# A change to a kernel

A Trainium2 kernel in raw Bass. Each change is traced through the code before it is run; then its result is given, and at the end why.

## The inputs

The reference program's inputs, by name, type and shape:

~~~text
x: float32 [16, 128, 512]
ctx_2048: float32 [16, 128, 512]
L0_attn_Wq: float32 [512, 512]
L0_attn_Wk: float32 [512, 128]
L0_attn_Wv: float32 [512, 128]
L0_attn_Wo: float32 [512, 512]
L0_attn_b_out: float32 [512]
L0_xattn_Wq: float32 [128, 128]
L0_xattn_bq: float32 [128]
L0_xattn_Wk: float32 [128, 128]
L0_xattn_bk: float32 [128]
L0_xattn_Wv: float32 [128, 128]
L0_xattn_bv: float32 [128]
L0_xattn_Wo: float32 [128, 128]
L0_xattn_bo: float32 [128]
L0_ffn_ln1_w: float32 [512]
L0_ffn_ln2_w: float32 [512]
L0_ffn_Wq: float32 [512, 512]
L0_ffn_Wk: float32 [512, 512]
L0_ffn_Wv: float32 [512, 512]
L0_ffn_Wo: float32 [512, 512]
L0_ffn_A: float32 [512, 16]
L0_ffn_B: float32 [16, 2048]
L0_ffn_W_in_base: float32 [2048, 512]
L0_ffn_W_up_base: float32 [2048, 512]
L0_ffn_W_down: float32 [512, 2048]
L1_attn_Wq: float32 [512, 512]
L1_attn_Wk: float32 [512, 512]
L1_attn_Wv: float32 [512, 512]
L1_attn_Wo: float32 [512, 512]
L1_attn_gamma: float32 [32]
L1_attn_beta: float32 [32]
L1_ffn_router_w: float32 [64, 512]
L1_ffn_router_bias: float32 [64]
L1_ffn_gate_w: float32 [64, 128, 512]
L1_ffn_up_w: float32 [64, 128, 512]
L1_ffn_down_w: float32 [64, 512, 128]
L1_ffn_sh_gate_w: float32 [2, 512, 512]
L1_ffn_sh_up_w: float32 [2, 512, 512]
L1_ffn_sh_down_w: float32 [2, 512, 512]
~~~

## The kernel

This version passes the check below. Parts that the changes do not touch are left out, as marked.

~~~python
import math
import concourse.bass as bass
from concourse import mybir
from contextlib import ExitStack
F32 = mybir.dt.float32
BF16 = mybir.dt.bfloat16
F32R = mybir.dt.float32r
U32 = mybir.dt.uint32
ACT = mybir.ActivationFunctionType
ALU = mybir.AluOpType
AX = mybir.AxisListType
P = 128
B = 16
D = 512
# ... lines 15 to 39 left out
    def sb(self, name, shape, dt=F32):
        return self.ctx.enter_context(self.nc.sbuf_tensor(name, shape, dt))
    def ps(self, name, shape, dt=F32):
        return self.ctx.enter_context(self.nc.psum_tensor(name, shape, dt))
    def sb_at(self, name, shape, dt, offset):
        return self.nc.alloc_sbuf_tensor_at(name, shape, dt, offset=FIRST_BYTE + offset)
# ... lines 46 to 57 left out
def cross_attention(nc, tag, H, x_in, q_stack, k_stack, v_rows, x_out, half_d, dt, wo_d=None, bo_d=None, place=None, earlier=None, follow=None):
    C = P // H
    L = 512
# ... lines 61 to 63 left out
    RING = 8
# ... lines 65 to 80 left out
    BANKS = 3
# ... lines 82 to 88 left out
    with Phase(nc) as ph:
        sem, sb = ph.sem, ph.sb
# ... lines 91 to 95 left out
        s1_ps, st_ps, o_ps = ph.ps_shared([(f"{tag}_s1", [P, 2, 2, L]), (f"{tag}_st", [P, BANKS, L]), (f"{tag}_o", [P, L])])
# ... lines 97 to 107 left out
        m_ld = [sem(f"{tag}_m_ld{i}") for i in range(2)]
# ... lines 109 to 159 left out
        def scores(pe, it, j, tt, i, pair=None):
# ... lines 161 to 174 left out
        def row_max(dve, it, j, tt, i, pair=None):
# ... lines 176 to 268 left out
            def split(self, pool):
                split_max(pool, 0, 0)
                place_v(pool, 0, 0)
                for j in range(1, AHEAD - 1):
                    split_max(pool, 0, j)
        tail = earlier(Head())
        begin = tail.begin if tail else AHEAD * 2 * KT
        def attend(lead):
# ... lines 277 to 283 left out
            o_norm = sb(f"{tag}_o_norm", [P, L])
# ... lines 285 to 296 left out
            with block:
# ... lines 298 to 352 left out
                def _(pe):
# ... lines 354 to 374 left out
                    def values(it, j, st, part):
# ... lines 376 to 383 left out
                        for i in range(2):
                            for half in range(2):
                                h = half * 2 + i
                                mm = nc.tensor.matmul(o_ps[32 * h:32 * h + 32, queries],
# ... lines 388 to 391 left out
                                                      skip_group_check=True)
                        if part == 1:
                            mm.then_inc(av_done, 1)
                    def project(b, bank, exps):
                        pe.wait_ge(const_ld, 16 * NCONST)
                        pe.wait_ge(o_normed, b + 1)
                        pe.wait_ge(exp_done, exps)
                        nc.tensor.matmul(st_ps[:, bank, :], wo[:, :], o_norm[:, :], start=True, stop=True
                                         ).then_inc(proj_full, 1)
# ... lines 401 to 653 left out
HEADS, HD = 16, 32
DK = D // P
NJ = P // HD
# ... lines 657 to 664 left out
def before(b, n):
    return not isinstance(b, int) or b + n < B
# ... lines 667 to 672 stand in the diff
    BLOCKS = 2 * DK
    with Phase(nc) as ph:
        sem, sb = ph.sem, ph.sb
        LEAD, STACKS, V_RAW = 130560, 65536, 84480
        lead_end = LEAD
        def lead_sb(name, shape, dt=F32):
            nonlocal lead_end
            tensor = ph.sb_at(f"{tag}_{name}", shape, dt, lead_end)
            lead_end += -(-math.prod(shape[1:]) * 4 // 32) * 32
# ... lines 682 to 689 stand in the diff
        ln_w = lead_sb("ln_w", [P, 2, DK])
        minus_half = lead_sb("minus_half", [P, 1])
        first_stats = lead_sb("first_stats", [P, 4, 6])
        first_mv = lead_sb("first_mv", [P, 4, 2])
        first_mean = lead_sb("first_mean", [P, 4])
# ... lines 695 to 701 stand in the diff
        k_t = ph.sb_at(f"{tag}_k_t", [P, 2, DK, N], F32, 3 * STACKS // 4)
        x1 = ph.sb_at(f"{tag}_x1", [P, 2, DK, P], F32, V_RAW)
        proj_ps, sc_ps, o_ps, misc_ps = ph.ps_shared([(f"{tag}_proj", [P, 2, D]), (f"{tag}_sc", [P, NJ, D]),
# ... lines 705 to 707 left out
        first_step, first_mean_done, first_rstd_done, halves_set, ident_ld = [sem(f"{tag}_{n}") for n in (
            "first_step first_mean_done first_rstd_done halves_set ident_ld").split()]
        mask_ld = sem(f"{tag}_mask_ld")
        w_ld = [sem(f"{tag}_w_ld{i}") for i in range(4)]
        x_ld = [sem(f"{tag}_x_ld{i}") for i in range(4)]
        h_stored = [sem(f"{tag}_h_stored{i}") for i in range(2)]
# ... lines 714 to 723 stand in the diff
            return m[:, :].rearrange("p (o s) -> p o s", o=1).to_broadcast([P, n, P])
        def second_bank(n):
            return (sc_ps[:, 0, :], sc_ps[:, 1, :], sc_ps[:, 2, :], o_ps[:, :])[n - 4]
        def tokens(n):
            return slice(n % 4 * P, (n % 4 + 1) * P)
# ... lines 729 to 745 left out
        def project(pe, k, bank):
            g, which, f = k // BLOCKS, k % BLOCKS // DK, k % DK
            if k % BLOCKS == 0:
                pe.wait_ge(x1_hi_done, 4 * (g + 1))
                pe.wait_ge(x1_lo_done, 4 * (g + 1))
            if g == 0 and f == 0:
                pe.wait_ge(w_hi_done, which + 1)
                pe.wait_ge(w_lo_done, which + 1)
            for t, (w, a) in enumerate(((w_hi, x1_hi), (w_lo, x1_hi), (w_hi, x1_lo))):
                for dk in range(DK):
                    mm = nc.tensor.matmul(proj_ps[:, bank, :], w[:, which, dk, f * P:(f + 1) * P],
                                          a[:, g % 2, dk, :], start=(t == 0 and dk == 0),
                                          stop=(t == 2 and dk == DK - 1))
            mm.then_inc(qk_full, 1)
# ... lines 760 to 788 left out
        class Lead:
# ... lines 790 to 820 left out
            def products(self, pe):
                pe.wait_ge(h_done, 2)
                for k in range(5):
                    if k >= 2:
                        pe.wait_ge(qk_done, k - 1)
                    project(pe, k, k % 2)
            def more_products(self, pe):
                for n in range(4, 8):
                    pe.wait_ge(rms_done, n + 1)
                    for dk in range(DK):
# ... lines 831 to 839 stand in the diff
                        mm = nc.tensor.matmul(misc_ps[:, f * R:(f + 1) * R], w_raw[:, 1, dk, f * P:(f + 1) * P],
# ... lines 841 to 853 stand in the diff
                                        ).then_inc(first_rstd_done, 1)
# ... lines 855 to 858 left out
            def first_weights(self, dve, which):
                dve.wait_ge(w_ld[which], 16)
                nc.vector.tensor_copy(w_hi[:, which, :, :], w_raw[:, which % 2, :, :]).then_inc(w_hi_done, 1)
                weights_lo(dve, which)
# ... lines 863 to 884 left out
            def first_tile(self, dve, n):
                take_x(dve, n, turn_ps[:, n, :] if n < 4 else second_bank(n))
                dve.wait_ge(x1_done, n + 1)
                nc.vector.tensor_copy(x1_hi[:, n // 4, :, tokens(n)], x1[:, n % 2, :, :]).then_inc(x1_hi_done, 1)
                x1_low(dve, n)
            def vector_unit(self, dve, j):
                if j == 5:
                    self.statistics(dve, 0)
                    self.scale(dve, 0)
                    self.first_weights(dve, 0)
# ... lines 895 to 898 left out
                if j == 7:
                    self.first_tile(dve, 2)
                    self.first_tile(dve, 3)
# ... lines 902 to 912 stand in the diff
            squares = sb(f"{tag}_squares", [P, D])
            x_rms = sb(f"{tag}_x_rms", [P, 2, D])
# ... lines 915 to 934 stand in the diff
                def _(sp):
                    def send_max(b):
                        sp.wait_ge(m_step, 5 * (b + 1))
                        for p in range(3):
                            sp.dma_start(m_row[p:P:HD, b % 2, :], m_parts[:, p, :]).then_inc(m_ld, 16)
                    def store_mod(b):
                        sp.wait_ge(mod_done, b + 1)
                        sp.dma_start(mod_out[b, :, :], mod[:, b % 2, :]).then_inc(mod_stored[b % 2], 16)
# ... lines 943 to 969 left out
                def _(pe):
# ... lines 971 to 977 left out
                    def project_first(c):
# ... lines 979 to 982 left out
                        else:
                            pe.wait_ge(v_done, max(c - 4, 1))
                        project(pe, 2 * c, 0)
                    def project_second(c):
                        if c >= B:
                            return
                        if c + 3 < B:
                            pe.wait_ge(h_done, c + 4)
                        else:
                            pe.wait_ge(qk_done, 2 * c)
                        project(pe, 2 * c + 1, 1)
                    def project_v(n):
                        c = n + 4
                        if n == 0:
                            pe.wait_ge(qk_done, BLOCKS - 1)
                        elif c < B:
                            pe.wait_ge(qk_done, 2 * c + 1)
# ... lines 1000 to 1011 stand in the diff
                            pe.wait_ge(qk_done, BLOCKS * (b // 4 + 1))
                        if b == 0:
                            pe.wait_ge(mask_ld, 16 * NMASK)
                            pe.wait_ge(h_done, 8)
                        if b == 0:
                            for j in range(NJ):
                                nc.tensor.matmul(sc_ps[:, j, :].rearrange("p (i s) -> p i s", i=DK), ident_bf[:, :],
                                                 bcast(mask), start=True, stop=False, skip_group_check=True)
                        else:
                            pe.wait_ge(mask_seeded, 2 * b)
                        for f in range(DK):
                            for j in range(NJ):
                                r = slice(HD * j, HD * j + HD)
                                mm = nc.tensor.matmul(sc_ps[:, j, f * P:(f + 1) * P], q_t[r, b // 4 % 2, f, tokens(b)],
                                                      k_t[r, b // 4 % 2, f, tokens(b)], start=False, stop=(f == DK - 1),
                                                      skip_group_check=True)
# ... lines 1028 to 1032 left out
                    def scores_t(b):
# ... lines 1034 to 1036 left out
                        pe.wait_ge(mask_t_seeded, b + 1)
                        for f in range(DK):
                            for j in range(NJ):
                                r = slice(HD * j, HD * j + HD)
                                nc.tensor.matmul(sc_ps[:, j, f * P:(f + 1) * P], k_t[r, b // 4 % 2, f, tokens(b)],
                                                 q_t[r, b // 4 % 2, f, tokens(b)], start=False, stop=False,
                                                 skip_group_check=True)
                        pe.wait_ge(m_ld, 48 * (b + 1))
                        for j in range(NJ):
                            nc.tensor.matmul(sc_ps[:, j, :], ones_bf[HD * j:HD * j + 3, :], m_row[HD * j:HD * j + 3, b % 2, :],
                                             start=False, stop=True, skip_group_check=True).then_inc(st_full, 1)
                    def values(b):
                        pe.wait_ge(v_done, b + 1)
# ... lines 1050 to 1073 stand in the diff
                    project_first(4)
# ... lines 1075 to 1082 stand in the diff
                        project_first(c)
                        if b >= 11:
                            pe.wait_ge(v_done, b + 1)
# ... lines 1086 to 1092 left out
                        if b >= 11:
                            pe.wait_ge(qk_done, 2 * B)
# ... lines 1095 to 1106 left out
                def _(act):
                    def norm(n):
# ... lines 1109 to 1116 left out
                        nc.scalar.activation(x_rms[:, n % 2, :], x[:, n % 4, :], ACT.Copy, scale=rstd[:, 0:1]
                                             ).then_inc(rms_done, 1)
                    def x1_high(n):
                        act.wait_ge(x1_done, n + 1)
# ... lines 1121 to 1131 stand in the diff
                            act.wait_ge(sums_full, b - 1)
                        nc.scalar.activation(probs[:, b % 2, j, :, :].rearrange("p f t -> p (f t)"), sc_ps[:, j, :],
                                             ACT.Exp).then_inc(exp_done, 1)
                    def tanh(b):
                        act.wait_ge(mod_full, b + 1)
                        if b >= 2:
                            act.wait_ge(mod_stored[b % 2], b // 2 * 16)
                        nc.scalar.activation(mod[:, b % 2, :], misc_ps[0:R, 0:P], ACT.Tanh).then_inc(mod_done, 1)
                    def seed_mask(b, pair):
                        act.wait_ge(exp_done, (b - 1) * NJ + 2 * pair + 2)
                        nc.scalar.activation(sc_ps[:, 2 * pair:2 * pair + 2, :].rearrange("p j (i s) -> p (j i) s", s=P),
                                             bcast(mask, 2 * DK), ACT.Copy).then_inc(mask_seeded, 1)
                    def seed_mask_t(b):
                        act.wait_ge(max_done, (b + 1) * NJ)
# ... lines 1146 to 1152 stand in the diff
                    take_qk(act, 9)
                    norm(9)
                    x1_high(8)
                    for b in range(B):
                        c = b + AHEAD
                        for j in range(NJ):
# ... lines 1159 to 1169 left out
                            take_qk(act, 2 * c + 1)
                        if b + 1 < B:
# ... lines 1172 to 1178 stand in the diff
                        if c + 4 < B:
                            x1_high(c + 4)
# ... lines 1181 to 1188 stand in the diff
                            dve.wait_ge(rstd_done, n - 8)
                        nc.vector.tensor_scalar(mean_eps[:, :], sumsq[:, :], 1.0 / D, RMS_EPS, ALU.mult, ALU.add
                                                ).then_inc(mean_done, 1)
                    def row_max(b):
                        if b >= 2:
                            dve.wait_ge(mT_full, b - 1)
                        for j in range(NJ):
                            dve.wait_ge(s1_full, b * NJ + j + 1)
# ... lines 1197 to 1199 left out
                    def split_max(b):
                        dve.wait_ge(mT_full, b + 1)
                        if b > 0:
                            dve.wait_ge(m_ld, 48 * b)
                        nc.vector.tensor_scalar(m_neg[:, :], sc_ps[0:HEADS, 0, 0:P], -1.0, None, ALU.mult).then_inc(m_step, 1)
# ... lines 1205 to 1207 left out
                        nc.vector.tensor_tensor(m_rest[:, :], m_neg[:, :], m_parts[:, 0, :], ALU.subtract).then_inc(m_step, 1)
# ... lines 1209 to 1211 left out
                        nc.vector.tensor_tensor(m_parts[:, 2, :], m_rest[:, :], m_parts[:, 1, :], ALU.subtract
                                                ).then_inc(m_step, 1)
                    def normalize(b):
# ... lines 1215 to 1230 stand in the diff
                    for b in range(B):
                        c = b + AHEAD
                        lead.vector_first(dve, b)
                        if b + 1 < B:
# ... lines 1235 to 1240 stand in the diff
                        lead.vector_last(dve, b)
                        if c + 5 < B:
                            mean(c + 5)
                        if c + 4 < B:
# ... lines 1245 to 1250 stand in the diff
                        if n > 8:
# ... lines 1252 to 1256 left out
def grouped_attention(nc, tag, x_in, x_t_in, x_out, wq_d, wk_d, wv_d, wo_d, bo_d, cos_d, sin_d, parity_d,
                      ident_d, half_d, ident_bf_d, mask_d, mask_t_d, ctx_in, next_w, next_bias_d, next_v_bias_d, next_cos_d,
                      next_sin_d, q_stack, k_stack, v_rows, head):
    KV, C, I = 8, 16, 4
    N = 4 * P
    BLOCKS = I + 1
# ... lines 1263 to 1268 left out
    with Phase(nc) as ph:
        sem, sb = ph.sem, ph.sb
        w_raw = sb(f"{tag}_w_raw", [P, DK, N + P])
        w_hi = sb(f"{tag}_w_hi", [P, DK, N + P], F32R)
        w_lo = sb(f"{tag}_w_lo", [P, DK, N + P], F32R)
# ... lines 1274 to 1281 left out
        probs = sb(f"{tag}_probs", [P, 2, 4, N])
        m_row = sb(f"{tag}_m_row", [P, 2, N], F32R)
        ident = sb(f"{tag}_ident", [P, P])
# ... lines 1285 to 1297 left out
        v_pad = sb(f"{tag}_v_pad", [P, 2, 4, KV, 32])
        maxes = sb(f"{tag}_maxes", [P, 2, KV * I])
        m_parts = sb(f"{tag}_m_parts", [KV * I, 2, P], F32R)
        recip = sb(f"{tag}_recip", [P, N])
        o_norm = sb(f"{tag}_o_norm", [P, N])
# ... lines 1303 to 1310 left out
        next_wq, next_wk, next_wv = [sb(f"{tag}_next_w{n}", [P, P]) for n in "qkv"]
# ... lines 1312 to 1321 left out
        proj_ps = ph.ps(f"{tag}_proj", [P, 2, N])
        o_ps = ph.ps(f"{tag}_o", [P, N])
        misc_ps = ph.ps(f"{tag}_misc", [P, N])
        const_ld = sem(f"{tag}_const_ld")
        w_ld = [sem(f"{tag}_w_ld{i}") for i in range(4)]
# ... lines 1327 to 1330 left out
        high_done, low_done, part_stored = [[sem(f"{tag}_{n}{i}") for i in "qk"]
                                            for n in ("high_done", "low_done", "part_stored")]
# ... lines 1333 to 1347 left out
        def tokens(n):
            return slice(n % 4 * P, (n % 4 + 1) * P)
# ... lines 1350 to 1425 left out
        def project_query(pe, n, bank=None):
# ... lines 1427 to 1431 left out
        def take(act, kind, n, bank=None):
# ... lines 1433 to 1676 left out
                def project(k):
                    g = k // BLOCKS
                    if k % BLOCKS == 0:
                        pe.wait_ge(x_hi_done, 4 * (g + 1))
                        if g < 2:
                            pe.wait_ge(x_lo_first, 4 * (g + 1))
                        else:
                            pe.wait_ge(x_lo_done, 4 * (g - 1))
                    if g == 0:
                        pe.wait_ge(w_hi_done, k + 1)
                        pe.wait_ge(w_lo_done, k + 1)
                    if k < BLOCKS:
                        if k >= 3:
                            pe.wait_ge(raw_done, k - 2)
                    else:
                        wait_bank_free(pe, 0, k)
                    for t, (w, a) in enumerate(((w_hi, x_hi), (w_lo, x_hi), (w_hi, x_lo))):
                        for dk in range(DK):
                            mm = nc.tensor.matmul(bank_of(0, k), w[:, dk, columns(k)], a[:, g % 2, dk, :],
                                                  start=(t == 0 and dk == 0), stop=(t == 2 and dk == DK - 1))
                    mm.then_inc(qk_full, 1)
# ... lines 1698 to 1852 left out
                def take_v(g):
                    act.wait_ge(v_full, g + 1)
                    if g < 2:
                        act.wait_ge(zeroed, g + 1)
                    else:
                        act.wait_ge(o_full, 4 * (g - 1))
                    for half in range(2):
                        nc.scalar.activation(
                            v_pad[:, g % 2, :, half:KV:2, C * half:C * half + C],
                            bank_of(VALUES, g).rearrange("p (n h a c) -> p n h a c", n=4, a=2, c=C)[:, :, :, half, :], ACT.Copy
                        ).then_inc(v_done, 1)
# ... lines 1864 to 2066 left out
def squared_attention(nc, tag, attend, x_in, x_out, wq_d, wk_d, wv_d, wo_d, gamma_d, beta_d, beta_col_d, ident_d, keep_t_d,
                      eps_sum_d, head_of_d, half_d, q_parts, q_scale, q_heads, head):
    N = 4 * P
    AHEAD = 5
    BLOCKS = 2 * DK
# ... lines 2072 to 2074 left out
        def sb(name, offset, shape, dt=F32):
            return ph.sb_at(f"{tag}_{name}", shape, dt, offset)
        w_hi = [sb(f"w_hi{n}", offset, [P, DK, D], F32R) for n, offset in enumerate((167424, 175616, 151040))]
        w_lo = [sb(f"w_lo{n}", offset, [P, DK, D], F32R) for n, offset in enumerate((183808, 192000, 159232))]
        w_raw = sb("w_raw", 200192, [P, DK, D])
# ... lines 2080 to 2091 left out
        recip = sb("recip", 102400, [P, D])
        o_norm = sb("o_norm", 104448, [P, 2, D])
# ... lines 2094 to 2099 left out
        ident = sb("ident", 208384, [P, P])
# ... lines 2101 to 2116 left out
        sc_ps, proj_ps, o_ps, misc_ps = ph.ps_shared([(f"{tag}_sc", [P, NJ, D]), (f"{tag}_proj", [P, 2, D]),
                                                      (f"{tag}_o", [P, D]), (f"{tag}_misc", [P, D])])
        (first_ps,) = ph.ps_shared([(f"{tag}_first", [P, 2, D])])
        const_ld = sem(f"{tag}_const_ld")
        w_ld = [sem(f"{tag}_w_ld{i}") for i in range(4)]
# ... lines 2122 to 2140 left out
        def tokens(n):
            return slice(n % 4 * P, (n % 4 + 1) * P)
# ... lines 2143 to 2168 left out
        def project(pe, k):
            g, which, f = k // BLOCKS, k % BLOCKS // DK, k % DK
            if k % BLOCKS == 0:
                pe.wait_ge(x_hi_done, 4 * (g + 1))
                pe.wait_ge(x_lo_done, 4 * (g + 1))
            if g == 0 and f == 0:
                pe.wait_ge(w_hi_done, which + 1)
                pe.wait_ge(w_lo_done, which + 1)
            for t, (w, a) in enumerate(((w_hi, x_hi), (w_lo, x_hi), (w_hi, x_lo))):
                for dk in range(DK):
                    mm = nc.tensor.matmul(proj_bank(k), w[which][:, dk, f * P:(f + 1) * P], a[g % 2][:, dk, :],
                                          start=(t == 0 and dk == 0), stop=(t == 2 and dk == DK - 1))
            mm.then_inc(qk_full, 1)
# ... lines 2182 to 2529 left out
                def take_v(b):
                    dve.wait_ge(v_full, b + 1)
                    dve.wait_ge(inv_done, b + 1)
                    if b >= 2:
                        dve.wait_ge(o_full, b - 1)
                    nc.vector.tensor_tensor(v[:, b % 2, :].rearrange("p (h c) -> p h c", c=HD),
                                            proj_ps[:, 0, :].rearrange("p (h c) -> p h c", c=HD),
                                            k_inv[:, b % 3, :].rearrange("p (h o) -> p h o", o=1
                                                                         ).to_broadcast([P, HEADS, HD]),
                                            ALU.mult).then_inc(v_done, 1)
# ... lines 2540 to 2615 left out
                def split(b):
                    n = 3 * b
                    i = b % 2
                    pool.wait_ge(high_done, b + 1)
                    pool.wait_ge(scaled_done, b + 1)
                    if b > 0:
                        pool.wait_ge(split_step, n)
                    nc.gpsimd.tensor_tensor(rest[:, :], x_scaled[:, :], parts[:, i, 0, :], ALU.subtract
                                            ).then_inc(split_step, 1)
                    pool.wait_ge(split_step, n + 1)
                    if b >= 2:
                        pool.wait_ge(parts_stored[i], b // 2 * 96)
                    nc.gpsimd.tensor_copy(parts[:, i, 1, :], rest[:, :]).then_inc(split_step, 1)
                    pool.wait_ge(split_step, n + 2)
                    nc.gpsimd.tensor_tensor(parts[:, i, 2, :], rest[:, :], parts[:, i, 1, :], ALU.subtract
                                            ).then_inc(split_step, 1)
# ... lines 2632 to 2651 left out
TOPK = 4
RING = 4
def feed_forward(nc, tag, attend, NF, h_t_in, x_in, x_out, w_in_d, w_up_d, w_down_d, half_d, mod_in, a_d, b_d, ctx_in,
                 k_parts, k_heads, follow):
    R = 16
    RS = 64 + R
    N = TOK * P
# ... lines 2659 to 2662 left out
        def sb(name, offset, shape, dt=F32):
            return ph.sb_at(f"{tag}_{name}", shape, dt, offset)
# ... lines 2665 to 2670 left out
        w_lo = sb("w_lo", 65536, [P, RING, 3, D], F32R)
# ... lines 2672 to 2674 left out
        w_raw = sb("w_raw", 130560, [P, 2, 3, D])
        w_hi = sb("w_hi", 142848, [P, RING, 3, D], F32R)
        mod = sb("mod", 204288, [RS, 2, N])
# ... lines 2678 to 2698 left out
        w_ld = [sem(f"{tag}_w_ld{i}") for i in range(2)]
        (w_hi_done, w_lo_done, h_hi_done, h_lo_done, hidden_hi_done, hidden_lo_done) = [sem(f"{tag}_{n}") for n in (
            "w_hi_done w_lo_done h_hi_done h_lo_done hidden_hi_done hidden_lo_done").split()]
# ... lines 2702 to 3094 left out
                    def split(b):
                        pool.wait_ge(ctx_ld, 16 * (b + 1))
                        if begun(96 * b):
                            pool.wait_ge(parts_stored, 96 * b)
                        pool.sem_inc(passed_pool, 1)
                        nc.gpsimd.tensor_copy(parts[:, 0, :], ctx[:, :]).then_inc(split_step, 1)
                        pool.wait_ge(split_step, 4 * b + 1)
                        nc.gpsimd.tensor_tensor(rest[:, :], ctx[:, :], parts[:, 0, :], ALU.subtract).then_inc(split_step, 1)
                        pool.wait_ge(split_step, 4 * b + 2)
                        pool.sem_inc(passed_pool, 1)
                        nc.gpsimd.tensor_copy(parts[:, 1, :], rest[:, :]).then_inc(split_step, 1)
                        pool.wait_ge(split_step, 4 * b + 3)
                        nc.gpsimd.tensor_tensor(parts[:, 2, :], rest[:, :], parts[:, 1, :], ALU.subtract
                                                ).then_inc(split_step, 1)
# ... lines 3109 to 3118 left out
CAP = 64
SLOTS = E * CAP
NSEL = B * TOPK
def mixture(nc, tag, attend, x_in, out, y_mid, y_rows, rw_d, rbias_d, ident_d, before_d, ones_d, iota_d, lane_d,
# ... lines 3123 to 3128 left out
    SLOT = 3
    WRING = 3
    N = TOK * P
    LEAD, LEAD_END = 0, 114528
    x_rows = x_in.rearrange("b t d -> (b t) d")
    with Phase(nc) as ph:
        sem, sb = ph.sem, ph.sb
        IN, UP, DOWN = range(3)
        lead_end = LEAD
        def lead_sb(name, shape, dt=F32):
            nonlocal lead_end
            tensor = ph.sb_at(f"{tag}_{name}", shape, dt, lead_end)
            size = math.prod(shape[1:]) * (2 if dt == BF16 else 4)
            lead_end += -(-size // 32) * 32
            assert lead_end <= LEAD_END
            return tensor
        h_early = ph.sb_at(f"{tag}_h_early", [P, GROUPS // 2, 2, TOK * DK * P], F32R, LEAD)
        early = lead_sb("early", [P, GROUPS // 2 * 2 * TOK * DK * P])
        ident = lead_sb("ident", [P, P])
        rw = lead_sb("rw", [P, DK, E])
        rbias = lead_sb("rbias", [P, E])
        earlier = lead_sb("earlier", [P, P], BF16)
        ones = lead_sb("ones", [P, P], BF16)
# ... lines 3152 to 3155 left out
        w_raw = lead_sb("w_raw", [P, 2, 3, D])
        w_hi = lead_sb("w_hi", [P, WRING, 3, D], F32R)
        w_lo = lead_sb("w_lo", [P, WRING, 3, D], F32R)
# ... lines 3159 to 3183 left out
        w_ld = [sem(f"{tag}_w_ld{i}") for i in range(2)]
# ... lines 3185 to 3233 left out
        def project(bank, which, n, g):
            parts = ((w_hi, hi(g)), (w_lo, hi(g)), (w_hi, lo(g)))
            for j, (w, a) in enumerate(parts):
                for dk in range(DK):
                    mm = nc.tensor.matmul(bank, w[:, n % WRING, which, dk * P:(dk + 1) * P], a[:, :, dk, :],
                                          start=(j == 0 and dk == 0), stop=(j == 2 and dk == DK - 1))
            return mm
# ... lines 3241 to 3367 left out
        probs, counts, pair = shifted, biased, prefix
# ... lines 3369 to 3395 left out
        rows = [early[:, i * 2560:i * 2560 + 2048].rearrange("p (k d) -> p k d", k=TOPK) for i in range(SLOT)]
        base = [early[:, i * 2560 + 2048:(i + 1) * 2560] for i in range(SLOT)]
        with nc.Block() as block:
# ... lines 3399 to 3884 left out
            def _(pool):
                def gather(n):
                    if n >= SLOT:
                        pool.wait_ge(rows_done, (n - SLOT + 1) * TOPK)
                    for k in range(TOPK):
                        col = n * TOPK + k
# ... lines 3891 to 3926 left out
def decoder(nc, i, out):
    def dram(name, shape, dt=F32):
# ... lines 3929 to 3940 left out
    h_t, mod = dram("f0_h_t", (B, P, DK, P)), dram("f0_mod", (B, 16, P))
# ... lines 3942 to 3949 left out
    y_mid, rows = dram("f1_y_mid", (B // 2, P, D)), dram("f1_rows", (SLOTS + 1, D))
# ... lines 3951 to 3963 left out
def kernel(**inputs):
# ... lines 3965 to 3971 left out
    def rows(m):
        return m.reshape(m.shape[0] // P, P, -1).transpose(1, 0, 2)
# ... lines 3974 to 3978 left out
    a["a0_wk"] = rows(w["L0_attn_Wk"])
    a["a0_wv"] = rows(w["L0_attn_Wv"])
    a["a0_wo"] = w["L0_attn_Wo"].reshape(8, 4, 16, D).transpose(0, 2, 1, 3).reshape(P, 4, D)
    a["a0_bo"] = np.broadcast_to(w["L0_attn_b_out"], (P, D))
    for n in "qkvo":
        a[f"c0_w{n}"] = w[f"L0_xattn_W{n}"].T
        a[f"a1_w{n}"] = rows(w[f"L1_attn_W{n}"].T)
# ... lines 3986 to 3993 stand in the diff
    a["f0_b3"] = np.zeros((80, 2048), np.float32)
    for r in (0, 32, 64):
# ... lines 3996 to 3998 left out
    a["f0_win"] = rows(w["L0_ffn_W_in_base"].T)
    a["f0_wup"] = rows(w["L0_ffn_W_up_base"].T)
# ... lines 4001 to 4044 left out
~~~

## The check

Each version is built for the chip and then run in the instruction-level simulator with its race detector on. The run must end, and the outputs must be finite and agree with the reference within bounds. A version can fail by a data race, a semaphore race, a deadlock, NaN or inf, wrong values, a read of memory that it has not written, or a refusal by the build. The simulator fills memory that was never written with NaN and refuses most reads of bytes that still belong to an earlier tile.

## Change 1, to the kernel above

~~~diff
--- before.py
+++ after.py
@@ -667,6 +667,7 @@
 def gate_attention(nc, tag, attend, x_in, h_t_out, mod_out, wq_d, wk_d, wv_d, wo_d, a_d, ln_d, ident_d, half_d,
                    ident_bf_d, mask_d, mask_t_d, follow):
     R = 16
+    V = HEADS * R
     SCALE = HD ** -0.5
     N = 4 * P
     AHEAD = 5
@@ -682,8 +683,10 @@
             assert lead_end <= 212832
             return tensor
         w_raw = lead_sb("w_raw", [P, 2, DK, D])
-        w_hi = lead_sb("w_hi", [P, 3, DK, D], F32R)
-        w_lo = lead_sb("w_lo", [P, 3, DK, D], F32R)
+        w_hi = lead_sb("w_hi", [P, 2, DK, D], F32R)
+        v_w = lead_sb("v_w", [P, DK, 2, V], F32R)
+        w_lo = lead_sb("w_lo", [P, 2, DK, D], F32R)
+        lead_end = 196096
         x = lead_sb("x", [P, 4, D])
         h_t = lead_sb("h_t", [P, 2, DK, P])
         ident = lead_sb("ident", [P, P])
@@ -695,7 +698,7 @@
         first_rstd = lead_sb("first_rstd", [P, 4])
         minus_halves = lead_sb("minus_halves", [P, 4])
         a_w = lead_sb("a", [P, DK, R])
-        wo_a = lead_sb("wo_a", [P, DK, R])
+        wo_a = lead_sb("wo_a", [P, DK, NJ, R])
         x1_hi = ph.sb_at(f"{tag}_x1_hi", [P, 2, DK, N], F32R, 0)
         q_t = ph.sb_at(f"{tag}_q_t", [P, 2, DK, N], F32, STACKS // 4)
         x1_lo = ph.sb_at(f"{tag}_x1_lo", [P, 2, DK, N], F32R, STACKS // 2)
@@ -714,10 +717,12 @@
         mod_stored = [sem(f"{tag}_mod_stored{i}") for i in range(2)]
         names = ("ones_done w_hi_done w_lo_done wo_a_full wo_a_done sumsq_done mean_done rstd_done rms_done tr_full "
                  "x1_done x1_hi_done x1_lo_done h_done qk_full qk_done v_full v_done s1_full max_done mT_full m_step m_ld "
-                 "st_full exp_done o_full sums_full recip_done o_normed mod_full mod_done mask_seeded mask_t_seeded").split()
+                 "st_full exp_done o_full sums_full recip_done o_normed mod_full mod_done mask_seeded mask_t_seeded "
+                 "v_w_full v_w_hi_done v_w_lo_done v_lo_done zeroed each_done wo_a_zero").split()
         (ones_done, w_hi_done, w_lo_done, wo_a_full, wo_a_done, sumsq_done, mean_done, rstd_done, rms_done, tr_full,
          x1_done, x1_hi_done, x1_lo_done, h_done, qk_full, qk_done, v_full, v_done, s1_full, max_done, mT_full, m_step,
-         m_ld, st_full, exp_done, o_full, sums_full, recip_done, o_normed, mod_full, mod_done, mask_seeded, mask_t_seeded) = [
+         m_ld, st_full, exp_done, o_full, sums_full, recip_done, o_normed, mod_full, mod_done, mask_seeded, mask_t_seeded,
+         v_w_full, v_w_hi_done, v_w_lo_done, v_lo_done, zeroed, each_done, wo_a_zero) = [
              sem(f"{tag}_{n}") for n in names]
         NCONST, NMASK = 2, 3
         def bcast(m, n=DK):
@@ -831,9 +836,8 @@
                         mm = nc.tensor.transpose(second_bank(n)[:, dk * P:(dk + 1) * P], x[:, n % 4, dk * P:(dk + 1) * P],
                                                  ident[:, :])
                     mm.then_inc(tr_full, 1)
-                for k in range(5, BLOCKS):
-                    pe.wait_ge(qk_done, k - 1)
-                    project(pe, k, k % 2)
+                pe.wait_ge(qk_done, 4)
+                project(pe, 5, 1)
                 pe.wait_ge(w_ld[3], 32)
                 for f in range(DK):
                     for dk in range(DK):
@@ -841,13 +845,38 @@
                                               a_w[:, dk, :], start=(dk == 0), stop=(dk == DK - 1),
                                               skip_group_check=True)
                 mm.then_inc(wo_a_full, 1)
+                for k in range(6, BLOCKS):
+                    pe.wait_ge(qk_done, k - 1)
+                    project(pe, k, k % 2)
+                pe.wait_ge(w_ld[2], 16)
+                pe.wait_ge(wo_a_done, NJ)
+                for pair in range(2):
+                    if pair == 0:
+                        pe.wait_ge(h_done, 8)
+                    for dk in (2 * pair, 2 * pair + 1):
+                        for f in range(DK):
+                            col = dk % 2 * V + f // 2 * P
+                            out = (o_ps, misc_ps)[pair][:, col:col + P].rearrange("p (j e r) -> p j e r", j=NJ, e=2)
+                            mm = nc.tensor.matmul(out[:, :, f % 2, :], w_raw[:, 0, f, dk * P:(dk + 1) * P], wo_a[:, f, :, :],
+                                                  start=True, stop=True, skip_group_check=True)
+                    mm.then_inc(v_w_full, 1)
             def take(self, act):
                 for k in range(BLOCKS):
                     take_qk(act, k)
-                act.wait_ge(wo_a_full, 1)
-                nc.scalar.activation(wo_a[:, :, :].rearrange("p f r -> p (f r)"), misc_ps[:, 0:DK * R], ACT.Copy
-                                     ).then_inc(wo_a_done, 1)
+                    if k == 5:
+                        act.wait_ge(wo_a_full, 1)
+                        act.wait_ge(wo_a_zero, 1)
+                        for j in range(NJ):
+                            r = slice(HD * j, HD * j + HD)
+                            nc.scalar.activation(wo_a[r, :, j, :], misc_ps[r, 0:DK * R].rearrange("p (f r) -> p f r", f=DK),
+                                                 ACT.Copy).then_inc(wo_a_done, 1)
+                for pair in range(2):
+                    act.wait_ge(v_w_full, pair + 1)
+                    nc.scalar.activation(v_w[:, 2 * pair:2 * pair + 2, 0, :],
+                                         (o_ps, misc_ps)[pair][:, :].rearrange("p (k c) -> p k c", k=2), ACT.Copy
+                                         ).then_inc(v_w_hi_done, 1)
             def power(self, pool):
+                nc.gpsimd.memset(wo_a[:, :, :, :], 0.0).then_inc(wo_a_zero, 1)
                 pool.wait_ge(first_mean_done, 1)
                 pool.wait_ge(halves_set, 1)
                 nc.gpsimd.tensor_tensor(first_rstd[:, :], first_mean[:, :], minus_halves[:, :], ALU.pow
@@ -902,11 +931,15 @@
                     self.first_weights(dve, 1)
             def logits(self, dve):
                 self.statistics(dve, 1)
-                self.first_weights(dve, 2)
                 self.scale(dve, 1)
             def weights_low(self, dve):
                 for n in range(4, 8):
                     self.first_tile(dve, n)
+                for pair in range(2):
+                    dve.wait_ge(v_w_hi_done, pair + 1)
+                    nc.vector.tensor_tensor(v_w[:, 2 * pair:2 * pair + 2, 1, :],
+                                            (o_ps, misc_ps)[pair][:, :].rearrange("p (k c) -> p k c", k=2),
+                                            v_w[:, 2 * pair:2 * pair + 2, 0, :], ALU.subtract).then_inc(v_w_lo_done, 1)
         attend(Lead())
         def attend_here(lead):
             sb(f"{tag}_placed", [P, (STACKS + 24576) // 4])
@@ -915,20 +948,22 @@
             ident_bf = sb(f"{tag}_ident_bf", [P, P], BF16)
             mask = sb(f"{tag}_mask", [P, P], BF16)
             mask_t = sb(f"{tag}_mask_t", [P, P], BF16)
-            ones = sb(f"{tag}_ones", [P, HD])
+            ones_half = sb(f"{tag}_ones_half", [P, 2, HD])
+            each = sb(f"{tag}_each", [P, R])
             ones_bf = sb(f"{tag}_ones_bf", [P, P], BF16)
             sumsq = sb(f"{tag}_sumsq", [P, 1])
             mean_eps = sb(f"{tag}_mean_eps", [P, 1])
             rstd = sb(f"{tag}_rstd", [P, 1])
-            v = sb(f"{tag}_v", [P, 2, D])
+            v_pad = sb(f"{tag}_v_pad", [P, 2, 2 * NJ, 2 * HD])
+            v_lo = sb(f"{tag}_v_lo", [P, V])
             maxes = sb(f"{tag}_maxes", [P, 2, HEADS])
             m_neg = sb(f"{tag}_m_neg", [HEADS, P])
             m_rest = sb(f"{tag}_m_rest", [HEADS, P])
             m_parts = sb(f"{tag}_m_parts", [HEADS, 3, P], BF16)
             m_row = sb(f"{tag}_m_row", [P, 2, D], BF16)
             probs = sb(f"{tag}_probs", [P, 2, NJ, DK, P])
-            recip = sb(f"{tag}_recip", [P, D])
-            o_norm = sb(f"{tag}_o_norm", [P, D])
+            recip = sb(f"{tag}_recip", [P, V])
+            o_norm = sb(f"{tag}_o_norm", [P, V])
             mod = sb(f"{tag}_mod", [R, 2, P])
             with nc.Block() as block:
                 @block.sync
@@ -1000,12 +1035,14 @@
                         else:
                             pe.wait_ge(v_done, n)
                         if n == 0:
-                            pe.wait_ge(w_hi_done, 3)
-                            pe.wait_ge(w_lo_done, 3)
-                        for t, (a, w) in enumerate(((x1_hi, w_hi), (x1_hi, w_lo), (x1_lo, w_hi))):
-                            for dk in range(DK):
-                                mm = nc.tensor.matmul(proj_ps[:, 0, :], a[:, n // 4 % 2, dk, tokens(n)], w[:, 2, dk, :],
-                                                      start=(t == 0 and dk == 0), stop=(t == 2 and dk == DK - 1))
+                            pe.wait_ge(v_w_lo_done, 2)
+                        for dk in range(DK):
+                            nc.tensor.matmul(proj_ps[:, 0, :], x1_hi[:, n // 4 % 2, dk, tokens(n)],
+                                             v_w[:, dk, :, :].rearrange("p a c -> p (a c)"), start=(dk == 0), stop=False,
+                                             skip_group_check=True)
+                        for dk in range(DK):
+                            mm = nc.tensor.matmul(proj_ps[:, 0, 0:V], x1_lo[:, n // 4 % 2, dk, tokens(n)], v_w[:, dk, 0, :],
+                                                  start=False, stop=(dk == DK - 1), skip_group_check=True)
                         mm.then_inc(v_full, 1)
                     def scores(b):
                         if b % 4 == 0:
@@ -1050,24 +1087,27 @@
                         pe.wait_ge(exp_done, (b + 1) * NJ)
                         if b > 0:
                             pe.wait_ge(o_normed, b)
-                        for f in range(DK):
+                        for two in range(2):
+                            for e in range(2):
+                                for j in range(NJ):
+                                    mm = nc.tensor.matmul(o_ps[HD * j:HD * j + HD, two * P:(two + 1) * P],
+                                                          v_pad[:, b % 2, two * NJ + j, e * HD:(e + 1) * HD],
+                                                          probs[:, b % 2, j, 2 * two + e, :], start=(e == 0), stop=(e == 1),
+                                                          skip_group_check=True)
+                        mm.then_inc(o_full, 1)
+                        for e in range(2):
                             for j in range(NJ):
-                                mm = nc.tensor.matmul(o_ps[HD * j:HD * j + HD, f * P:(f + 1) * P],
-                                                      v[:, b % 2, (f * NJ + j) * HD:(f * NJ + j + 1) * HD],
-                                                      probs[:, b % 2, j, f, :], start=True, stop=True, skip_group_check=True)
-                        mm.then_inc(o_full, 1)
-                        if b > 0:
-                            pe.wait_ge(mod_done, b)
-                        for j in range(NJ):
-                            mm = nc.tensor.matmul(misc_ps[HD * j:HD * j + HD, :].rearrange("p (f t) -> p f t", f=DK),
-                                                  ones[:, :], probs[:, b % 2, j, :, :], start=True, stop=True,
-                                                  skip_group_check=True)
+                                mm = nc.tensor.matmul(o_ps[HD * j:HD * j + HD, V:2 * V].rearrange("p (f t) -> p f t", f=2),
+                                                      ones_half[:, e, :], probs[:, b % 2, j, e:DK:2, :], start=(e == 0),
+                                                      stop=(e == 1), skip_group_check=True)
                         mm.then_inc(sums_full, 1)
                     def modulate(b):
                         pe.wait_ge(o_normed, b + 1)
-                        for f in range(DK):
-                            mm = nc.tensor.matmul(misc_ps[0:R, 0:P], wo_a[:, f, :], o_norm[:, f * P:(f + 1) * P],
-                                                  start=(f == 0), stop=(f == DK - 1))
+                        if b > 0:
+                            pe.wait_ge(mod_done, b)
+                        for f in range(2):
+                            mm = nc.tensor.matmul(misc_ps[0:R, 0:P], each[:, :], o_norm[:, f * P:(f + 1) * P],
+                                                  start=(f == 0), stop=(f == 1), skip_group_check=True)
                         mm.then_inc(mod_full, 1)
                     scores(0)
                     project_v(0)
@@ -1075,8 +1115,8 @@
                     transpose_max(0)
                     project_second(4)
                     transposes(8)
-                    pe.wait_ge(wo_a_done, 1)
-                    pe.wait_ge(ones_done, 2)
+                    pe.wait_ge(each_done, 1)
+                    pe.wait_ge(ones_done, 5)
                     for b in range(B):
                         c = b + AHEAD
                         scores_t(b)
@@ -1121,11 +1161,11 @@
                         wait_x1_free(act, n)
                         nc.scalar.activation(x1_hi[:, n // 4 % 2, :, tokens(n)], x1[:, n % 2, :, :], ACT.Copy
                                              ).then_inc(x1_hi_done, 1)
-                    def take_v(n):
+                    def take_v_lo(n):
                         act.wait_ge(v_full, n + 1)
-                        if n >= 2:
-                            act.wait_ge(o_full, n - 1)
-                        nc.scalar.activation(v[:, n % 2, :], proj_ps[:, 0, :], ACT.Copy).then_inc(v_done, 1)
+                        if n > 0:
+                            act.wait_ge(v_done, n)
+                        nc.scalar.activation(v_lo[:, :], proj_ps[:, 0, V:2 * V], ACT.Copy).then_inc(v_lo_done, 1)
                     def exps(b, j):
                         act.wait_ge(st_full, b * NJ + j + 1)
                         if b >= 2:
@@ -1146,7 +1186,7 @@
                         nc.scalar.activation(sc_ps[:, 1:NJ, :].rearrange("p j (i s) -> p (j i) s", s=P),
                                              bcast(mask_t, (NJ - 1) * DK), ACT.Copy).then_inc(mask_t_seeded, 1)
                     norm(8)
-                    take_v(0)
+                    take_v_lo(0)
                     take_qk(act, 8)
                     act.wait_ge(mask_ld, 16 * NMASK)
                     seed_mask_t(0)
@@ -1172,7 +1212,7 @@
                             seed_mask_t(b + 1)
                         lead.scalar_second(act, b)
                         if b + 1 < B:
-                            take_v(b + 1)
+                            take_v_lo(b + 1)
                         lead.scalar_last(act, b)
                         if c + 5 < B:
                             norm(c + 5)
@@ -1181,8 +1221,23 @@
                     tanh(B - 1)
                 @block.vector
                 def _(dve):
-                    nc.vector.memset(ones[:, :], 1.0).then_inc(ones_done, 1)
+                    for e in range(2):
+                        nc.vector.memset(ones_half[:, e, R * e:R * e + R], 1.0).then_inc(ones_done, 1)
+                        nc.vector.memset(ones_half[:, e, R - R * e:2 * R - R * e], 0.0).then_inc(ones_done, 1)
                     nc.vector.memset(ones_bf[:, :], 1.0).then_inc(ones_done, 1)
+                    nc.vector.tensor_reduce(each[:, :], ident[:, :].rearrange("p (k r) -> p r k", r=R), AX.X, ALU.add
+                                            ).then_inc(each_done, 1)
+                    def take_v(n):
+                        dve.wait_ge(v_lo_done, n + 1)
+                        if n == 0:
+                            dve.wait_ge(zeroed, 1)
+                        if n >= 2:
+                            dve.wait_ge(o_full, n - 1)
+                        shape = "p (g e r) -> p g e r"
+                        nc.vector.tensor_tensor(
+                            v_pad[:, n % 2, :, :].rearrange("p g (q r) -> p g q r", r=R)[:, :, 0:4:3, :],
+                            proj_ps[:, 0, 0:V].rearrange(shape, e=2, r=R), v_lo[:, :].rearrange(shape, e=2, r=R), ALU.add
+                        ).then_inc(v_done, 1)
                     def mean(n):
                         dve.wait_ge(sumsq_done, n - 7)
                         if n > 8:
@@ -1215,16 +1270,17 @@
                         dve.wait_ge(sums_full, b + 1)
                         if b > 0:
                             dve.wait_ge(o_normed, b)
-                        nc.vector.reciprocal(recip[:, :], misc_ps[:, :]).then_inc(recip_done, 1)
+                        nc.vector.reciprocal(recip[:, :], o_ps[:, V:2 * V]).then_inc(recip_done, 1)
                         dve.wait_ge(recip_done, b + 1)
                         if b > 0:
                             dve.wait_ge(mod_full, b)
-                        nc.vector.tensor_tensor(o_norm[:, :], o_ps[:, :], recip[:, :], ALU.mult).then_inc(o_normed, 1)
+                        nc.vector.tensor_tensor(o_norm[:, :], o_ps[:, 0:V], recip[:, :], ALU.mult).then_inc(o_normed, 1)
                     def next_tile(n):
                         take_x(dve, n, proj_ps[:, 1, :])
                         x1_low(dve, n)
                     mean(8)
                     row_max(0)
+                    take_v(0)
                     split_max(0)
                     mean(9)
                     next_tile(8)
@@ -1235,6 +1291,8 @@
                             row_max(b + 1)
                             split_max(b + 1)
                         normalize(b)
+                        if b + 1 < B:
+                            take_v(b + 1)
                         if b == 9:
                             for i in range(2):
                                 dve.wait_ge(h_stored[i], 16 * (B // 2))
@@ -1245,6 +1303,7 @@
                             next_tile(c + 4)
                 @block.gpsimd
                 def _(pool):
+                    nc.gpsimd.memset(v_pad[:, :, :, :], 0.0).then_inc(zeroed, 1)
                     pool.wait_ge(const_ld, 16 * NCONST)
                     for n in range(8, B):
                         pool.wait_ge(mean_done, n - 7)
@@ -3986,8 +4045,9 @@
     a["c0_bqk"] = np.stack([w["L0_xattn_bq"], w["L0_xattn_bk"]], 1)
     a["c0_bv"] = np.broadcast_to(np.tile(w["L0_xattn_bv"], 4), (P, D))
     a["c0_bo"] = w["L0_xattn_bo"].reshape(P, 1)
-    for n in "qkv":
+    for n in "qk":
         a[f"f0_w{n}"] = rows(w[f"L0_ffn_W{n}"].T)
+    a["f0_wv"] = rows(w["L0_ffn_Wv"])
     a["f0_wo"] = rows(w["L0_ffn_Wo"])
     a["f0_a"] = rows(w["L0_ffn_A"])
     a["f0_a3"] = np.zeros((P, 4, 80), np.float32)
~~~

### Trace

1. The hunks in order.
   - Header: adds `V = HEADS * R` = 256.
   - Lead buffers: `w_hi` and `w_lo` drop to two weights, `v_w` is new, `lead_end = 196096`, and `wo_a` becomes [P,4,4,16].
   - Semaphores: seven new.
   - Lead PE: projection 5, then Wo·A, then 6 and 7, then four-by-four products into `o_ps` and `misc_ps`.
   - Lead ACT: four `wo_a` block copies and `v_w` high. Lead Pool: memset of `wo_a`. Lead DVE: `v_w` low.
   - Main buffers: `ones_half`, `each`, `v_pad`, `v_lo`, smaller `recip` and `o_norm`.
   - Main PE: `project_v`, `values`, `modulate`. ACT: `take_v_lo`. DVE: memsets, `each`, `take_v`, `normalize`. Pool: memset of `v_pad`.
   - Host: `f0_wv` is no longer transposed.

2. Lead space in bytes. `w_raw` 130560+16384=146944; `w_hi` to 163328; `v_w` (4·2·256·4=8192) to 171520; `w_lo` to 187904, below 196096. Then `x` to 204288, `h_t` to 208384, `ident` to 208896, `ln_w` 208928, `minus_half` 208960, `first_stats` 209056, `first_mv` 209088, `first_mean` 209120, `first_rstd` 209152, `minus_halves` 209184, `a_w` 209440, `wo_a` 210464. The assert allows 212832. `v_w` lies where `w_hi[2]` lay, and `w_lo` still starts at 171520. Main buffers: +128+64+1024-2048, so smaller.

3. Removed third weight. `first_weights(dve, 2)` goes, and with it the PE waits for `w_hi_done, 3` and `w_lo_done, 3`. The remaining printed waits reach `which + 1` = 2. Slot `w_raw[:, 0]` is now read by PE after `w_ld[2], 16`. The DMA issue lines are left out; their slot choice follows `which % 2`.

4. Algebra of the folded weight. `rows(Wv)` gives `w_raw[p,0,f,d] = Wv[f*128+p, d]`. `wo_a` is zero except that partitions 32j..32j+31 hold block j. The product for dk has d on partitions and, for every j, 16 columns for head (f,j). Output column = `dk % 2 * V + f // 2 * P` + 32j + 16(f%2) + r. For f=3, j=2 in dk=0 that is 128+64+16+r. Shapes are [128,4,16] on both sides. Each product is a single `start=True, stop=True`; the Trainium skill's page on PSUM says the flag clears bits, not data, so earlier columns stay.

5. `wo_a` bytes. Does PE read an unset zero or an unset block? Pool's memset increments `wo_a_zero`; ACT waits `wo_a_zero, 1`, writes four slices, and each increments `wo_a_done`; PE waits `wo_a_done, NJ`. Closed, zeros included. ACT partition starts are 0, 32, 64, 96.

6. Banks in the lead. `o_ps` held tile 7 (`second_bank(7)`). PE waits `h_done, 8` before pair 0, the same value that releases the other tile banks in `scores(0)`. `misc_ps` is rewritten only after the four copies. ACT reads bank pair 0 after `v_w_full, 1` while PE writes `misc_ps`, another bank. DVE reads after `v_w_hi_done, pair + 1`. PE touches `o_ps` again only after `v_w_lo_done, 2`. The Wo·A product now precedes projections 6 and 7, in the same function after the transposes. Whether the earlier phase has let go of that bank by then rests on left-out lines.

7. Does the lead form a cycle? PE: project 5 after `qk_done, 4`, then `wo_a_full`. ACT: `take_qk` for 0..5, then `wo_a_full, 1`, then copies, then k=6. PE project 6 waits `qk_done, 5`, already reachable; project 7 waits 6, given before ACT's wait on Wo·A; ACT takes 6 and 7 afterwards. PE waits `h_done, 8`; DVE reaches it through `first_tile(4..7)`, fed by transposes already issued, and only then waits for `v_w_hi_done`. ACT's `take` now stands behind DVE's `weights_low`; the calls around those hooks are left out, and no printed line closes a cycle.

8. `v_w` split. ACT writes `[:, 2p:2p+2, 0, :]` from a bank seen as [P,2,256], rounding to F32R. DVE subtracts with one PSUM and one SBUF input. dk = 2·pair + k agrees with `dk % 2 * V`.

9. `project_v`. First four products write all 512 columns: hi·hi in 0:256 and hi·lo in 256:512. The next four add lo·hi into 0:256 with `start=False`, where bits are set. The upper half never gets `stop=True`; the skill's PSUM page says `last_mm` has no observable effect and permits a synchronised mid-group read. The read waits for `v_full`.

10. `take_v`. ACT copies the upper half after `v_full, n+1` and `v_done, n`; DVE adds after `v_lo_done, n+1`. Source groups: 8×2×16. Destination: q index `0:4:3` picks 0 and 3, two entries, so head e=0 sits at 0:16 and e=1 at 48:64 of each 64. Does a stepped slice round up? `half:KV:2` with half=1 must give four in passing code, and the diff needs two of 0:4:3 and two of 1:4:2; the same rule gives both.

11. `v_pad` lifetimes. n=0 waits `zeroed, 1`; n=1 follows on DVE, with PE ordered through `v_done`. n=2 waits `o_full, 1`, meaning `values(0)` has read slot 0. n=15 waits `o_full, 14`, for `values(13)`, slot 1. `v_lo` is reused only after `v_done, n`.

12. `values`. For j, lhsT with e=0 is [v|0], with e=1 [0|v]. In one quadrant and bank the order is two=0 e=0 start, e=1 add, then two=1 start, add, then sums start, add. Could a later start spoil an open group? Each earlier group is complete when the next starts, and different j use different quadrants. Output partition 32j+16e+r, column 128·two+t, uses probs f=2·two+e.

13. Sums. `ones_half`: e=0 ones 0:16, zeros 16:32; e=1 the reverse. All 32 columns are written, four increments plus `ones_bf` = five, matching `ones_done, 5`. `e:DK:2` picks f=e and e+2, matching the value columns. DVE reads `o_ps` only after `sums_full, b+1`, so sharing the bank with values is safe; `values(b+1)` waits `o_normed, b+1`.

14. `each`: the reduction over k gives 1 where p%16==r, summing over j and e; the two f products sum `two`. All 16 heads arrive. `ident` has no direct DVE wait here; DVE's `v_w_hi_done, 2` follows PE products issued after its identity transposes, so the load is ordered if PE's own left-out wait on it is. `each_done, 1` guards PE.

15. `modulate`. The `mod_done, b` wait moves from `values` to just before the only main-phase writer of `misc_ps`. At b=0 the bank's DVE reader is covered by `v_w_lo_done, 2`. `o_norm` keeps `mod_full, b`.

16. Main deadlock trial. Start: PE scores(0), project_v(0), project_first(4) waits `v_done, 1`. ACT norm(8), take_v_lo(0). DVE mean(8), row_max(0), take_v(0), then split_max(0), which needs the later max transpose. Placed before it, take_v(0) frees PE. Pool zeroes before its first wait. Middle, b=6: DVE split_max(7), normalize(6), take_v(7) needs project_v(7); PE's c=11 first projection needs only `v_done, 7` from take_v(6), and the second needs `h_done, 15`, from the prior trip's next_tile(14). b=7: project_first(12) needs `v_done, 8`, behind normalize(6), whose values(6) belong to trip 6; the exact call line is left out. Last, b=14: take_v(15) needs project_v(15), waiting `v_done, 15`, given at b=13. b=15 takes none.

17. Bank 0 of `proj_ps`: the next project_first waits for `v_done`, now meaning both ACT and DVE have read it, so moving the increment to DVE loses nothing. On ACT, `take_v_lo` retains the `v_full` wait before `lead.scalar_last`.

18. Weighing. No printed line gives a fault. What remains open is hidden: the placing of lead hooks against the earlier phase (a hang or a bank race), and the total of semaphores. The riskiest new access is PE's write of folded weights over `o_ps`, closed by `pe.wait_ge(h_done, 8)`, with its later reuse closed by `pe.wait_ge(v_w_lo_done, 2)`. The forecast is a pass.

Verdict before the run: it passes the check (chance of passing: 79 in 100).

### Result

The version passed the check. It also gave the right result on a Trainium2 chip.

## Why change 1 passed

A near version failed with a data race:

~~~text
PsumBankConflict: PSUM bank conflict (core 0): Activation READ(g0_misc) and the earlier PE WRITE(g0_misc) both use PSUM bank 7, partitions 0-31, and nothing orders them: the earlier instruction is PE instruction #3935 and engine Activation is only synchronized with PE instructions through #3918.
Prior Instruction I-12548 :  PE Matmult out=[dt.float32@g0_misc_set:[[512, 32], [1, 256]]] in=[dt.float32@g0_probs_set+2048:[[4096, 128], [256, 2], [1, 128]], dt.float32@g0_ones_half_set:[[64, 128], [1, 32]]] start_tensor_calc=True stop_tensor_calc=False tile_size=(128, 32) tile_position=(0, 0) 
[cut]
~~~

From that version to this one:

~~~diff
--- before.py
+++ after.py
@@ -687,4 +687,5 @@
         v_w = lead_sb("v_w", [P, DK, 2, V], F32R)
         w_lo = lead_sb("w_lo", [P, 2, DK, D], F32R)
+        lead_end = 196096
         x = lead_sb("x", [P, 4, D])
         h_t = lead_sb("h_t", [P, 2, DK, P])
@@ -1097,5 +1098,5 @@
                         for e in range(2):
                             for j in range(NJ):
-                                mm = nc.tensor.matmul(misc_ps[HD * j:HD * j + HD, 0:V].rearrange("p (f t) -> p f t", f=2),
+                                mm = nc.tensor.matmul(o_ps[HD * j:HD * j + HD, V:2 * V].rearrange("p (f t) -> p f t", f=2),
                                                       ones_half[:, e, :], probs[:, b % 2, j, e:DK:2, :], start=(e == 0),
                                                       stop=(e == 1), skip_group_check=True)
@@ -1106,5 +1107,5 @@
                             pe.wait_ge(mod_done, b)
                         for f in range(2):
-                            mm = nc.tensor.matmul(misc_ps[0:R, V:V + P], each[:, :], o_norm[:, f * P:(f + 1) * P],
+                            mm = nc.tensor.matmul(misc_ps[0:R, 0:P], each[:, :], o_norm[:, f * P:(f + 1) * P],
                                                   start=(f == 0), stop=(f == 1), skip_group_check=True)
                         mm.then_inc(mod_full, 1)
@@ -1176,5 +1177,5 @@
                         if b >= 2:
                             act.wait_ge(mod_stored[b % 2], b // 2 * 16)
-                        nc.scalar.activation(mod[:, b % 2, :], misc_ps[0:R, V:V + P], ACT.Tanh).then_inc(mod_done, 1)
+                        nc.scalar.activation(mod[:, b % 2, :], misc_ps[0:R, 0:P], ACT.Tanh).then_inc(mod_done, 1)
                     def seed_mask(b, pair):
                         act.wait_ge(exp_done, (b - 1) * NJ + 2 * pair + 2)
@@ -1270,5 +1271,5 @@
                         if b > 0:
                             dve.wait_ge(o_normed, b)
-                        nc.vector.reciprocal(recip[:, :], misc_ps[:, 0:V]).then_inc(recip_done, 1)
+                        nc.vector.reciprocal(recip[:, :], o_ps[:, V:2 * V]).then_inc(recip_done, 1)
                         dve.wait_ge(recip_done, b + 1)
                         if b > 0:
~~~

The place that could most easily have broken is `misc_ps`. The old kernel kept `pe.wait_ge(mod_done, b)` in `values`, before the sums overwrote that bank. The change moves that wait into `modulate`.

The near version moved the wait but still wrote the sums to `misc_ps[..., 0:V]`. `tanh` read `misc_ps[0:R, V:V + P]`, so `values(b+1)` could write while ACT read. The message names Activation READ(g0_misc) against PE #3935, whose `ones_half` operand and 256 columns identify the sums product. The reader is likely `tanh`, since no ACT id is printed. Disjoint columns do not help: by the Trainium skill's PSUM page, two engines on the same bank and quadrant at once collide.

Here the sums go to `o_ps[..., V:2 * V]`. In the main phase `misc_ps` has one printed writer, `modulate`. It first passes `pe.wait_ge(mod_done, b)`, so `tanh(b-1)` has read the bank. The sums share `o_ps` with the values, and both are read by DVE alone. `dve.wait_ge(sums_full, b + 1)` orders the read after them, and `pe.wait_ge(o_normed, b)` protects the next write. The bank and quadrant rule comes from the skill page, and the message applies it.

The trace in hindsight. The forecast was right. Steps 13 and 15 decided the reported conflict on `misc_ps`: `sums_full` and `o_normed` guard the shared `o_ps` bank, and the moved `mod_done` wait stands before the only main-phase writer of `misc_ps`. Step 18 named the lead's `o_ps` write as the riskiest access, while the near run broke on `misc_ps`, which step 15 had closed. Steps 3, 6, 7, 14 and 16 rested partly on left-out lines: slot choice, the earlier phase's release of `misc_ps`, hook placement, the identity load and call lines. The pass settles those for the simulator, semaphore total included. The chip run gave the right result but does not prove each ordering.

To carry over. When a wait moves from one PSUM write to a later one, list every write that stood behind it, and check each against other engines' readers of the same bank and quadrant, even at disjoint columns.
